# A change to a kernel

A Trainium2 kernel in raw Bass. Each change is traced through the code before it is run; then its result is given, and at the end why.

## The inputs

From the reference program:

~~~python
kernel_name = 'mk_gps_d1_gnn_r8_6ba634'
~~~

The reference program's inputs, by name, type and shape:

~~~text
x: float32 [6250, 256]
src: int32 [200000]
dst: int32 [200000]
L0_gnn_W_l: float32 [256, 256]
L0_gnn_b_l: float32 [256]
L0_gnn_W_r: float32 [256, 256]
L0_gnn_W_ln: float32 [256, 256]
L0_mix_w_qkv: float32 [256, 768]
L0_mix_b_qkv: float32 [768]
L0_mix_kln_g: float32 [32]
L0_mix_kln_b: float32 [32]
L0_mix_vln_g: float32 [32]
L0_mix_vln_b: float32 [32]
L0_mix_w1: float32 [256, 256]
L0_mix_b1: float32 [256]
L0_mix_w2: float32 [256, 256]
L0_mix_b2: float32 [256]
L0_ffn_Wr: float32 [256, 8]
L0_ffn_W1s: float32 [256, 1024]
L0_ffn_b1s: float32 [1024]
L0_ffn_W2s: float32 [1024, 256]
L0_ffn_b2s: float32 [256]
L0_ffn_W1p: float32 [8, 256, 1024]
L0_ffn_b1p: float32 [8, 1024]
L0_ffn_W2p: float32 [8, 1024, 256]
L0_ffn_b2p: float32 [8, 256]
~~~

## The kernel

This version passes the check below. Parts that the changes do not touch are left out, as marked.

~~~python
import concourse.bass as bass
from concourse import mybir
from contextlib import ExitStack
F32 = mybir.dt.float32
I16 = mybir.dt.int16
I32 = mybir.dt.int32
U32 = mybir.dt.uint32
ALU = mybir.AluOpType
ACT = mybir.ActivationFunctionType
AX = mybir.AxisListType.X
RMAX = bass.bass_isa.ReduceOp.max
IND = bass.IndirectOffsetOnAxis
ds = bass.ds
P = 128
NODES, D = 6250, 256
EDGES = 200000
NT = -(-NODES // P)
NP = NT * P
KD = D // P
U = 7
RING = 4
KT = 7
KI = -(-NT // KT)
NKV = NT
SLOT = ((0, 1), (2, 3), (4, 5), (6,))
assert KI * KT == NT
NI = -(-EDGES // (P * U * RING))
NG = NI * RING
HEADS, HC = 8, 32
NH2 = 2 * HEADS
F = 1024
KF = F // P
E, TOPK = 8, 2
AHEAD = 2
PADROWS = NP + P
AREA = NP + P
SLOTS = E * AREA + P
BOTH = 2 * P
LAG = -(-(E * (BOTH - 1) + 1) // (TOPK * P))
PICK = LAG + 2
FIRST = PICK + 1
PAIRS = NT + 1 - FIRST
REST = NT * TOPK - 2 * PAIRS
STEPS = (REST * P + E * (P - 1)) // P
STEPS += STEPS % 2
EPS = 1e-5
XCH = 7
RW = D + 2
def node_steps(eng, p_r, begin, step, plain):
    touched = eng.alloc_register("touched")
    eng.reg_mov(p_r, 0)
    def both(edges):
        with eng.If_lt(p_r, 1):
            step(0, edges, second=False)
        with eng.Else():
            step(eng.snap(p_r, min_val=1, max_val=NT - 1), edges)
        eng.reg_add(p_r, p_r, 1)
    with eng.Fori(KI, NI) as it:
        edges = begin(it)
        eng.reg_mov(touched, edges[1])
        with eng.If_lt(p_r, touched):
            both(edges)
        with eng.Else():
            plain(edges)
    p = eng.snap(p_r, min_val=0, max_val=NT - 1)
    with eng.Fori(p, NT):
        both(None)
    step(NT, None, first=False)
class Word:
    def __init__(self, eng, row, most, name="word"):
        self.eng, self.row, self.most = eng, row, most
        self.word = eng.alloc_register(name)
    def look_up(self, it):
        self.eng.reg_mov(self.word, self.eng.value_load(self.row[:, ds(NI - it, 1)], min_val=0, max_val=self.most))
    def now(self):
        return self.eng.snap(self.word, min_val=0, max_val=self.most)
class Own:
    def __init__(self, eng, sem, ready):
        self.eng, self.sem, self.ready = eng, sem, ready
        self.done = eng.alloc_register("own_done")
        eng.reg_mov(self.done, 0)
    def step(self, ins, constant_wait=False):
        ins.then_inc(self.sem, 1)
        self.eng.reg_add(self.done, self.done, 1)
        if constant_wait:
            self.eng.wait_ge(*self.ready)
        self.eng.wait_ge(self.sem, self.done)
def gps_layer(nc, x, idx, dst, wl, bl, wr, wln, wkv, bkv, wq, bq, kvg, kvb, w1, b1, w2, b2, wrt,
# ... lines 89 to 91 left out
    with ctx:
        def sb(name, shape, dt=F32):
            return ctx.enter_context(nc.sbuf_tensor(name, shape, dt))
        def pb(name, shape):
            return ctx.enter_context(nc.psum_tensor(name, shape, F32))
        def sem(name):
            return ctx.enter_context(nc.semaphore(name))
        xn_d = nc.dram_tensor("xn_d", [NKV * P, D], F32, kind="Internal").ap()
        slot_d = nc.dram_tensor("slot_d", [SLOTS, RW], F32, kind="Internal").ap()
# ... lines 101 to 152 left out
        NS = NG + 2
# ... lines 154 to 225 left out
        WIDE, SEVERAL = 2 ** RING, 4 ** RING
        names = """wts const dstin xin xn xnst aggz ext extr span own_dve
            idx0 idx1 idx2 idx3 oneh pass_ added xoneh xpass
            wk wkc kvt kvtc proj kvn sq ssq ve sd kvp kvs kvc kvcs kvm at atc bqk bqc m1 c1
            xr xnr mean tm tc sage mix1 relu g1 mix2 x2 ve2 sd2 xf xfp txf xfc lg h gl y o ost
            mx ex sel cnt pos pay sc tab
            pick taken rows rin rb dt dtc dh dgl dy dyg dw1 dw2
            bp w1p0 w1p1 w2p0 w2p1 pads tok0 tok1 bias0 bias1 xg0 xg1 yt ytc yh ygl yy yg0 yg1 scat""".split()
        S = {n: sem(f"s_{n}") for n in names}
        s_row = [sem(f"s_row{b}") for b in range(RING)]
        block = ctx.enter_context(nc.Block())
        def rows(ap, t, n=P):
            return ap[ds(t * n, n), :]
        def at_group(it, b):
            return it * -RING + (RING * NI + 1 - b)
        def at_tile(p):
            return p * -1 + (NT - 1)
# ... lines 243 to 252 left out
        WTS = 16 * len(loads)
        @block.sync
        def _(sp):
# ... lines 256 to 267 left out
            def load_idx(b, rev):
                sp.dma_start(idx_s[b][:, :], idx[ds(RING * rev + (RING - 1 - b), 1), :, :].squeeze(0)
                             ).then_inc(S[f"idx{b}"], 16)
            def next_idx(b, it, rev):
                sp.wait_ge(s_row[b], 16 * U * (it + 1))
                load_idx(b, rev)
# ... lines 274 to 281 left out
            sp.dma_start(b2p_s, b2p.unsqueeze(0).to_broadcast([P, E, D])).then_inc(S["bp"], 16)
            e_r, o_r, picks = (sp.alloc_register(n) for n in ("expert", "first_row", "picks"))
            for r in (e_r, o_r, picks):
                sp.reg_mov(r, 0)
            unpicked, unpaired = sp.alloc_register("unpicked"), sp.alloc_register("unpaired")
            sp.reg_mov(unpicked, PICK - 1)
            sp.reg_mov(unpaired, FIRST - 1)
            def look_up_pick():
                sp.reg_add(picks, picks, 1)
                sp.wait_ge(S["const"], 3)
                sp.wait_ge(S["pick"], picks)
                sp.reg_mov(e_r, sp.value_load(pick_s[0:1, 0:1], min_val=0, max_val=E - 1))
                sp.reg_mov(o_r, sp.value_load(pick_s[0:1, 1:2], min_val=0, max_val=SLOTS - BOTH))
                sp.sem_inc(S["taken"], 1)
            def load_pair(p):
# ... lines 297 to 309 left out
                sp.dma_start(w2p_s[0], w2p[ds(e, 1), :, :].squeeze(0).rearrange("(j p) d -> p j d", p=P)
                             ).then_inc(S["dw2"], 16)
            def step(p, edges, first=True, second=True):
                t, done = at_tile(p), p * -1 + NT
                if first:
# ... lines 315 to 317 left out
                if edges is not None:
                    plain(edges)
                if second and first:
                    if not isinstance(p, int):
                        with sp.If_lt(unpicked, p_r):
                            look_up_pick()
                            load_pair(p)
                if second:
                    sp.wait_ge(S["o"], p + 1)
                    sp.dma_start(rows(out, done), o_s[:, :]).then_inc(S["ost"], 16)
            rev_r = sp.alloc_register("next_rows")
            def plain(edges):
                rev = edges[0] * -1 + (NI - 1)
                sp.reg_mov(rev_r, sp.snap(rev - ((rev + 63) >> 6)))
                for b in range(RING):
                    next_idx(b, edges[0], sp.snap(rev_r, min_val=0, max_val=NI - 1))
                    if b == 0:
                        word.look_up(edges[0] + 1)
            sp.wait_ge(S["c1"], 1)
            word = Word(sp, word_s[0:1, 0, :], WIDE * NT - 1)
            word.look_up(KI)
            p_r = sp.alloc_register("tile")
            node_steps(sp, p_r, lambda it: (it, word.now() >> RING), step, plain)
            sp.wait_ge(S["tab"], 1)
            flag, turned = sp.alloc_register("flag"), sp.alloc_register("turned")
            def load_weights(h, s):
                e = sp.value_load(tabi_s[0:1, 0, ds(s, 1)], min_val=0, max_val=E - 1)
                return (lambda: sp.dma_start(w1p_s[1 - h], w1p[ds(e, 1), :, :].squeeze(0).rearrange("(k p) f -> p k f", p=P)
                                             ).then_inc(S[f"w1p{h}"], 16),
                        lambda: sp.dma_start(w2p_s[1 - h], w2p[ds(e, 1), :, :].squeeze(0).rearrange("(j p) d -> p j d", p=P)
                                             ).then_inc(S[f"w2p{h}"], 16))
            def load_rows(h, s):
                o = sp.value_load(tabi_s[0:1, 1, ds(s, 1)], min_val=0, max_val=SLOTS - P)
                sp.dma_start(xg_s[h], slot_d[ds(o, P), :]).then_inc(S[f"xg{h}"], 16)
            for load in load_weights(0, 0):
                load()
            sp.wait_ge(S["sc"], 32 * (NT + 1))
            for e in range(E):
                o = sp.value_load(pad_i[0:1, e:e + 1], min_val=0, max_val=SLOTS - P)
                sp.dma_start(slot_d[ds(o, P), :], pad_s).then_inc(S["pads"], 16)
            sp.dma_start(slot_d[SLOTS - P:SLOTS, :], pad_s).then_inc(S["pads"], 16)
            sp.wait_ge(S["pads"], 16 * (E + 1))
            for h in range(2):
                load_rows(h, h)
            sp.wait_ge(S["dh"], KF * (PAIRS + 1))
            sp.wait_ge(S["dy"], PAIRS + 1)
            for load in load_weights(1, 1):
                load()
            with sp.Fori(0, STEPS // 2) as it:
                for h in range(2):
                    s = 2 * it + h
                    o = sp.value_load(tabi_s[0:1, 1, ds(s + AHEAD, 1)], min_val=0, max_val=SLOTS - P)
                    same = sp.value_load(tabi_s[0:1, 2, ds(s + AHEAD, 1)], min_val=0, max_val=1)
                    sp.reg_mov(turned, sp.snap(s + 1))
                    sp.wait_ge(S[f"tok{h}"], it + 1)
                    sp.wait_ge(S["yt"], turned)
                    sp.dma_start(xg_s[h], slot_d[ds(o, P), :]).then_inc(S[f"xg{h}"], 16)
                    sp.reg_mov(flag, same)
                    with sp.If_lt(flag, 1):
                        first, second = load_weights(h, s + AHEAD)
                        sp.wait_ge(S["yh"], s * KF + KF)
                        first()
                        sp.wait_ge(S["yy"], s + 1)
                        second()
                    with sp.Else():
                        sp.wait_ge(S["yh"], s * KF + KF)
                        sp.dma_start(tick_s[h], w1p[0, 0:1, 0:KF]).then_inc(S[f"w1p{h}"], 16)
                        sp.dma_start(tick_s[2 + h], w1p[0, 0:1, 0:KF]).then_inc(S[f"w2p{h}"], 16)
            for h in range(2):
                sp.wait_ge(S[f"w1p{h}"], 16 * (STEPS // 2 + 1))
                sp.wait_ge(S[f"w2p{h}"], 16 * (STEPS // 2 + 1))
                sp.wait_ge(S[f"xg{h}"], 16 * (STEPS // 2 + 1))
        @block.gpsimd
        def _(pool):
            nc.gpsimd.memset(ones_s[:, :], 1.0).then_inc(S["const"], 1)
            nc.gpsimd.memset(eps_s[:, :], EPS)
            nc.gpsimd.memset(zero_s[:, :], 0.0).then_inc(S["const"], 1)
            for b in range(RING):
                last = nc.gpsimd.memset(ring[b][:, :, D:RW], 1.0)
            last.then_inc(S["const"], 1)
            pool.wait_ge(S["const"], 3)
            for i in (2, 3):
                pool.dma_start(out[NP + i * P // 4:NP + (i + 1) * P // 4, :], zero_s[0:P // 4, :]
                               ).then_inc(S["scat"], 16)
                pool.dma_start(slot_d[SLOTS - P + i:SLOTS - P + i + 1, 0:D], zero_s[0:1, :]).then_inc(S["sc"], 16)
            nc.gpsimd.memset(agg_s[:, :, :], 0.0).then_inc(S["aggz"], 1)
            pool.wait_ge(S["ext"], 1)
            nc.gpsimd.partition_all_reduce(extr_s[:, :], ext_s[:, :], P, RMAX).then_inc(S["extr"], 1)
            pool.wait_ge(S["xnst"], 16 * (NT // XCH))
            turn = pool.alloc_register("turn")
            turn16 = pool.alloc_register("turn16")
            group = pool.alloc_register("group")
            pool.reg_mov(group, 1)
            pool.reg_mov(turn16, 16)
            def gather_edges(b):
                pool.wait_ge(S["const"], 3)
                pool.wait_ge(S[f"idx{b}"], turn16)
                pool.wait_ge(S["pass_"], group)
                for u in range(U):
                    pool.indirect_dma_start(
                        out=ring[b][:, u, 0:D], out_offset=None, in_=xn_d,
                        in_offset=IND(ap=idx_s[b][:, u:u + 1], axis=0)).then_inc(s_row[b], 16)
                pool.reg_add(group, group, 1)
            def plain(edges):
                for b in range(RING):
                    gather_edges(b)
                pool.reg_add(turn16, turn16, 16)
            with pool.Fori(0, KI) as it:
                plain((it,))
            def next_edges(edges):
                word.look_up(edges[0] + 1)
                plain(edges)
            def scatter_slots():
                pool.wait_ge(S["const"], 3)
                pool.wait_ge(S["pay"], turn)
                for k in range(TOPK):
                    pool.indirect_dma_start(out=slot_d, out_offset=IND(ap=posi_s[:, k:k + 1], axis=0),
                                            in_=xfp_s[:, k, :], in_offset=None).then_inc(S["sc"], 16)
            def add_pair(h):
                pool.wait_ge(S["const"], 3)
                pool.wait_ge(S["dyg"], pairs)
                pool.wait_ge(S["scat"], pairs32)
                pool.wait_ge(S["ost"], stored)
                pool.indirect_dma_start(out=out, out_offset=IND(ap=stok2_s[:, h:h + 1], axis=0),
                                        in_=yg2_s[:, h, :], in_offset=None, compute_op=ALU.add).then_inc(S["scat"], 16)
            def step(p, edges, first=True, second=True):
                if edges is not None:
                    word.look_up(edges[0] + 1)
                for b in range(RING):
                    if edges is not None:
                        gather_edges(b)
                    if b == 1 and second:
                        with pool.If_lt(unpaired, turn):
                            pool.reg_add(pairs, pairs, 1)
                            pool.reg_add(stored, stored, 16)
                            add_pair(0)
                    if b == 2 and second:
                        with pool.If_lt(one, turn):
                            scatter_slots()
                        with pool.If_lt(unpaired, turn):
                            add_pair(1)
                            pool.reg_add(pairs32, pairs32, 32)
                if edges is not None:
                    pool.reg_add(turn16, turn16, 16)
                pool.reg_add(turn, turn, 1)
            pool.wait_ge(S["sc"], 32)
            pool.reg_mov(turn, 0)
            one = pool.alloc_register("one")
            pool.reg_mov(one, 1)
            pool.wait_ge(S["span"], 2)
            word = Word(pool, word_s[0:1, 0, :], WIDE * NT - 1)
            word.look_up(KI)
            unpaired, pairs, pairs32, stored = (pool.alloc_register(n) for n in ("unpaired", "pairs", "pairs32", "stored"))
            pool.reg_mov(unpaired, FIRST)
            pool.reg_mov(pairs, 1)
            pool.reg_mov(pairs32, 32)
            pool.reg_mov(stored, 16 * (FIRST - 2))
            p_r = pool.alloc_register("tile")
            node_steps(pool, p_r, lambda it: (it, word.now() >> RING), step, next_edges)
            scatter_slots()
            pool.wait_ge(S["ost"], 16 * NT + 16)
            pool.reg_add(pairs, pairs, 1)
            add_pair(0)
            pool.wait_ge(S["scat"], 32 * PAIRS + 16)
            add_pair(1)
            turn2 = pool.alloc_register("turn2")
            pool.reg_mov(turn2, 2)
            done16 = pool.alloc_register("done16")
            pool.reg_mov(done16, 32 * (PAIRS + 1))
            with pool.Fori(0, STEPS // 2) as it:
                for h in range(2):
                    pool.wait_ge(S["const"], 3)
                    pool.wait_ge(S[f"yg{h}"], turn2)
                    pool.wait_ge(S["scat"], done16)
                    pool.indirect_dma_start(out=out, out_offset=IND(ap=stok_s[h][:, 0:1], axis=0),
                                            in_=yg_s[h][:, :], in_offset=None, compute_op=ALU.add
                                            ).then_inc(S["scat"], 16)
                    pool.reg_add(done16, done16, 16)
                pool.reg_add(turn2, turn2, 1)
            pool.wait_ge(S["scat"], 32 * (PAIRS + 1) + 16 * STEPS)
        @block.scalar
        def _(act):
            with act.Fori(0, NT // XCH) as c:
                act.wait_ge(S["ve"], c + 1)
                nc.scalar.activation(sd_s[:, 0:XCH], ve_s[:, 0:XCH], ACT.Sqrt).then_inc(S["sd"], 1)
                act.wait_ge(S["xn"], c + 1)
                act.dma_start(xn_d[ds(c * (XCH * P), XCH * P), :].rearrange("(t p) d -> p t d", p=P),
                              x_s[:, ds(c * XCH, XCH), :]).then_inc(S["xnst"], 16)
            act.wait_ge(S["const"], 3)
            act.wait_ge(S["wts"], WTS)
            def copy_xt_kv(m):
                act.wait_ge(S["kvt"], m + 1)
                if m >= 2:
                    act.wait_ge(S["proj"], m - 1)
                nc.scalar.activation(xt_s[:, m % 2 * 2:m % 2 * 2 + 2, :], p_t[:, 0:2, :], ACT.Identity,
                                     bias=ones_s[:, 0:1]).then_inc(S["kvtc"], 1)
            def plus_one(m):
                act.wait_ge(S["kvn"], m + 1)
                if m >= 2:
                    act.wait_ge(S["kvs"], m - 1)
                nc.scalar.activation(kvp_s[m % 2].rearrange("p c s e -> p (c s e)"), kvn_s, ACT.Identity,
                                     scale=valid_s[:, m:m + 1], bias=valid_s[:, m:m + 1]).then_inc(S["kvp"], 1)
            copy_xt_kv(0)
            for m in range(NT):
                if m + 1 < NT:
                    copy_xt_kv(m + 1)
                if m:
                    plus_one(m - 1)
                act.wait_ge(S["proj"], m + 1)
                if m:
                    act.wait_ge(S["ssq"], m)
                nc.scalar.activation(sq_s, p_kv[m], ACT.Square).then_inc(S["sq"], 1)
                act.wait_ge(S["ssq"], m + 1)
                nc.scalar.activation(sd_s[:, :], ve_s[:, :], ACT.Sqrt, bias=eps_s[:, 0:1], scale=1.0 / HC
                                     ).then_inc(S["sd"], 1)
            plus_one(NT - 1)
            act.wait_ge(S["bqk"], 1)
            nc.scalar.activation(c_s[:, 0:2], p_h[1][:, 0, 0:2], ACT.Copy).then_inc(S["bqc"], 1)
            for n in ("tc", "relu", "g1"):
                act.sem_inc(S[n], 1)
            act.sem_inc(S["gl"], KF + 1)
            act.sem_inc(S["xfp"], 1)
            pairs, unpaired = act.alloc_register("pairs"), act.alloc_register("unpaired")
            act.reg_mov(pairs, 0)
            act.reg_mov(unpaired, FIRST - 1)
            def pair(between=None):
                act.reg_add(pairs, pairs, 1)
                k = act.snap(pairs, min_val=1, max_val=PAIRS)
                act.wait_ge(S["dt"], k + 1)
                nc.scalar.activation(xgt_s[:, :, :].rearrange("p k t -> p (k t)"), p_a[:, :, :].rearrange("p a b -> p (a b)"),
                                     ACT.Copy).then_inc(S["dtc"], 1)
                act.wait_ge(S["rb"], k)
                for j in range(KF):
                    if between is not None and j == KF // 2:
                        between()
                    act.wait_ge(S["dh"], k * KF + j + 1)
                    nc.scalar.activation(hid2_s[:, j, :], p_h[j % 2][:, 0:2, :].rearrange("p a b -> p (a b)"), ACT.Gelu,
                                         bias=b1_h[0][:, j:j + 1]).then_inc(S["dgl"], 1)
            def step(p, edges, first=True, second=True):
                def gelus(*js):
                    for j in js if second else ():
                        act.wait_ge(S["h"], p * KF + j + 1)
                        nc.scalar.activation(hid_s[:, j, :], p_h[(j + 1) % 2][:, 0, :], ACT.Gelu,
                                             bias=b1s_s[:, j:j + 1]).then_inc(S["gl"], 1)
                def exps():
                    act.wait_ge(S["mx"], p)
                    nc.scalar.activation(rv_s[:, 1:2], rv_s[:, 0:1], ACT.Exp).then_inc(S["ex"], 1)
                def keep_xf():
                    act.wait_ge(S["xf"], p)
                    act.wait_ge(S["sc"], 32 * p)
                    for k in range(TOPK):
                        r = nc.scalar.activation(xfp_s[:, k, 0:D], xf_s[:, :], ACT.Copy)
                    r.then_inc(S["xfp"], 1)
                nc.scalar.activation(warm_s[:, :], zero_s[:, 0:1], ACT.Gelu)
                if second:
                    act.wait_ge(S["txf"], p)
                    act.wait_ge(S["y"], p)
                    nc.scalar.activation(xft_s[:, :, :], p_t[:, 0:2, :], ACT.Copy).then_inc(S["xfc"], 1)
                    if not first:
                        keep_xf()
                    if not isinstance(p, int):
                        with act.If_lt(unpaired, p_r):
                            pair()
                    elif p >= FIRST:
                        pair(exps)
                gelus(0, 1)
                if first:
                    act.wait_ge(S["tm"], p + 1)
                    act.wait_ge(S["mix2"], p + 1)
                    nc.scalar.activation(xt_s[:, :, :], p_t[:, :, :], ACT.Copy).then_inc(S["tc"], 1)
# ... lines 588 to 600 left out
                gelus(5)
                if second and first:
                    keep_xf()
                gelus(6)
                if edges is not None:
                    word.look_up(edges[0] + 1)
                gelus(7)
                if second and first:
                    exps()
                if first:
# ... lines 611 to 614 left out
            word.look_up(KI)
            p_r = act.alloc_register("tile")
            node_steps(act, p_r, lambda it: (it, word.now() >> RING), step, lambda edges: word.look_up(edges[0] + 1))
            act.sem_inc(S["ygl"], 2)
            def copy_xt(s, h):
                act.wait_ge(S["yt"], s + 1)
                nc.scalar.activation(yxt_s[h], p_t[:, 0:KD, :], ACT.Copy).then_inc(S["ytc"], 1)
# ... lines 622 to 633 left out
        def _(dve):
            V = nc.vector
            own = Own(dve, S["own_dve"], (S["const"], 3))
            for n in ("x2", "o", "pos", "pay", "yg0", "yg1", "rin", "taken", "dyg"):
                dve.sem_inc(S[n], 1)
            dve.wait_ge(S["dstin"], 16)
            def pads_first(to):
                V.tensor_copy(to[:, 0:2 * U], dst32_s[:, NG * U:])
                return V.tensor_copy(to[:, 2 * U:], dst32_s[:, 0:NG * U])
# ... lines 643 to 675 left out
            def group_of(row, b):
                return row[0:1, RING + 1 - b:][:, 0:RING * (NI - 1) + 1:RING]
# ... lines 678 to 687 left out
            def pack(row, total, spare, terms):
                terms = [(group_of(source, b + shift), float(first * base ** b))
                         for source, shift, first, base in terms for b in range(RING)]
                for i, (part, factor) in enumerate(terms):
                    to = word_s[:, row, 1:] if i == len(terms) - 1 else spare
                    own.step(V.scalar_tensor_tensor(out=to, in0=part, scalar=factor, in1=total,
                                                    op0=ALU.mult, op1=ALU.add))
                    total, spare = spare, total
# ... lines 696 to 701 left out
            V.memset(word_s[:, :, 0:1], 0.0).then_inc(S["span"], 1)
            xq = dve.alloc_register("extra_dve")
            dve.reg_mov(xq, 1)
            dve.wait_ge(S["span"], 2)
            dve.wait_ge(S["aggz"], 1)
            def hot(g, b, t=None):
                out, rows = onehot[:, b % 2, :, :], iota_s[:, :].unsqueeze(1).to_broadcast([P, U, P])
                to = (row_s if t is None else dst_s)[:, ds(g * U, U)].unsqueeze(2).to_broadcast([P, U, P])
                if t is None:
                    return V.tensor_tensor(out, to, rows, ALU.is_equal)
                return V.scalar_tensor_tensor(out=out, in0=to, scalar=tcol_s[:, ds(t, 1)], in1=rows,
                                              op0=ALU.subtract, op1=ALU.is_equal)
            def add(b, t):
                a = agg_s[:, ds(t, 1), :]
                return V.tensor_tensor(a, a, p_agg[b % 2].unsqueeze(1), ALU.add)
            wide = dve.alloc_register("wide_dve")
            several = [dve.alloc_register(f"several{i}") for i in range(2)]
            last_r = dve.alloc_register("last_tile")
            word = Word(dve, word_s[0:1, 1, :], SEVERAL * NT - 1)
            tiles = Word(dve, word_s[0:1, 2, :], 64 ** RING - 1, "last_tiles")
            def look_up(it):
                word.look_up(it)
                tiles.look_up(it)
            def begin(it):
                bits = word.now()
                return it, bits >> (2 * RING), bits, tiles.now(), [dve.snap(last_r, min_val=0, max_val=NT - 1)]
            def extra(g, b, hi):
                lo = dve.value_load(span_s[0:1, ds(g + NS, 1)], min_val=0, max_val=NT - 1)
                with dve.Fori(lo, hi) as t:
                    t = dve.snap(t, min_val=0, max_val=NT - 1)
                    hot(g, b, t).then_inc(S["xoneh"], 1)
                    dve.wait_ge(S["const"], 3)
                    dve.wait_ge(S["xpass"], xq)
                    own.step(add(b, t))
                    dve.reg_add(xq, xq, 1)
            def prepare(edges, b, later=False):
                state(edges, b)
                if b > 1:
                    narrow(edges, b)
                if not later:
                    prepare_rest(edges, b)
            def state(edges, b):
                it, _, bits, tiles, last = edges
                dve.reg_mov(several[b % 2], (bits >> (RING + b - 1)) & 1)
                last.append(dve.snap((tiles >> (6 * (b - 1))) & 63).with_bounds(min_val=0, max_val=NT - 1))
                if b == RING:
                    dve.reg_mov(last_r, last[b])
            def narrow(edges, b):
                it, _, bits, tiles, last = edges
                dve.reg_mov(wide, (bits >> (b - 1)) & 1)
                with dve.If_eq(wide, 0):
                    hot(at_group(it, b), b).then_inc(S["oneh"], 1)
            def prepare_rest(edges, b):
                g = at_group(edges[0], b)
                dve.reg_mov(wide, (edges[2] >> (b - 1)) & 1)
                with dve.If_eq(wide, 1):
                    extra(g, b, edges[4][b])
                    hot(g, b, edges[4][b]).then_inc(S["oneh"], 1)
            def prepare_next(g):
                dve.reg_mov(wide, word.word)
                dve.reg_mov(wide, dve.snap(wide, min_val=0, max_val=SEVERAL * NT - 1) & 1)
                with dve.If_eq(wide, 0):
                    hot(g, 1).then_inc(S["oneh"], 1)
# ... lines 765 to 768 left out
                def ready():
                    dve.wait_ge(S["const"], 3)
                    dve.wait_ge(S["pass_"], g + RING + 1)
                    dve.wait_ge(S["added"], g + 1)
# ... lines 773 to 798 left out
            def squares(m):
                dve.wait_ge(S["sq"], m + 1)
                V.tensor_reduce(ve_s[:, :], sq_s.rearrange("p (g c) -> p g c", c=HC), AX, ALU.add
                                ).then_inc(S["ssq"], 1)
            def scale(m):
                dve.wait_ge(S["sd"], m + NT // XCH + 1)
                own.step(V.reciprocal(rs_s[:, :], sd_s[:, :]))
                if m:
                    dve.wait_ge(S["kvp"], m)
                V.tensor_tensor(kvn_s.rearrange("p (g c) -> p g c", c=HC), p_kv[m].rearrange("p (g c) -> p g c", c=HC),
                                rs_s[:, :].unsqueeze(2).to_broadcast([P, NH2, HC]), ALU.mult).then_inc(S["kvn"], 1)
# ... lines 810 to 813 left out
            dve.reg_mov(several[0], lo)
            with dve.If_lt(several[0], last_r):
                extra(start, 0, hi)
            dve.reg_mov(several[0], 0)
# ... lines 818 to 844 left out
            own.step(V.tensor_copy(cur, base_s[0:1, :]), True)
            pairs, picks, e_next, e_now = (dve.alloc_register(n) for n in ("pairs", "picks", "expert_next", "expert_now"))
            unpicked, unpaired = dve.alloc_register("unpicked"), dve.alloc_register("unpaired")
            for r, v in ((pairs, 0), (picks, 0), (e_next, 0), (e_now, 0), (unpicked, PICK - 1), (unpaired, FIRST - 1)):
                dve.reg_mov(r, v)
            def pair_in():
                dve.reg_add(pairs, pairs, 1)
                dve.reg_mov(e_now, e_next)
                k = dve.snap(pairs, min_val=1, max_val=PAIRS)
                dve.wait_ge(S["const"], 3)
                dve.wait_ge(S["rows"], 16 * k)
                dve.wait_ge(S["scat"], 32 * k)
                V.tensor_copy(stok2_s[:, :], rows2_s[:, :, D:D + 1].squeeze(2).bitcast(I32))
                own.step(V.tensor_copy(gate2_s[:, :], rows2_s[:, :, D + 1:RW].squeeze(2)))
                dve.sem_inc(S["rin"], 1)
            def next_bias():
                e = dve.snap(e_next, min_val=0, max_val=E - 1)
                dve.wait_ge(S["const"], 3)
                dve.wait_ge(S["bp"], 32)
                V.tensor_copy(b1_h[0][:, :], b1p_s[:, ds(e, 1), :].squeeze(1)).then_inc(S["rb"], 1)
            def pick(p):
                dve.reg_add(picks, picks, 1)
                k = dve.snap(picks, min_val=1, max_val=PAIRS)
                dve.wait_ge(S["const"], 3)
# ... lines 869 to 881 left out
            def pair_out():
                k = dve.snap(pairs, min_val=1, max_val=PAIRS)
                e = dve.snap(e_now, min_val=0, max_val=E - 1)
                dve.wait_ge(S["const"], 3)
                dve.wait_ge(S["dy"], k + 1)
                for h in range(2):
                    i = V.tensor_tensor(yg2_s[:, h, :], p_y[:, h, :], b2p_s[:, ds(e, 1), :].squeeze(1), ALU.add)
                own.step(i)
                for h in range(2):
                    i = V.tensor_scalar(yg2_s[:, h, :], yg2_s[:, h, :], gate2_s[:, h:h + 1], None, ALU.mult)
                i.then_inc(S["dyg"], 1)
# ... lines 893 to 895 left out
            def by_head(a):
                return a.rearrange("p (h e) -> p h e", e=HC)
# ... lines 898 to 935 left out
            def mean(p, edges):
                t = at_tile(p)
                dve.wait_ge(S["added"], NG + 1 if edges is None else RING * edges[0] + 1)
                own.step(V.tensor_scalar(c_s[:, 0:1], agg_s[:, ds(t, 1), D:D + 1].squeeze(1), 1.0, None, ALU.max))
                own.step(V.reciprocal(c_s[:, 1:2], c_s[:, 0:1]))
                V.tensor_scalar(mean_s[:, :], agg_s[:, ds(t, 1), 0:D].squeeze(1), c_s[:, 1:2], None, ALU.mult
                                ).then_inc(S["mean"], 1)
            def choose(p):
                dve.wait_ge(S["lg"], p)
                own.step(V.tensor_copy(rt_s[:, 1, :], p_c[:, 0, 0:E]), True)
                own.step(V.max(rt_s[:, 2, :], rt_s[:, 1, :]), True)
                own.step(V.max_index(ri_s[:, :], rt_s[:, 2, :], rt_s[:, 1, :]))
                dve.wait_ge(S["ex"], p)
                V.tensor_tensor(rv_s[:, 0:1], rt_s[:, 2, 1:2], rt_s[:, 2, 0:1], ALU.subtract).then_inc(S["mx"], 1)
                own.step(V.tensor_copy(rv_s[:, 6:8], ri_s[:, 0:2]))
                own.step(V.tensor_tensor(oh_s[:, :, :], iota_s[:, 0:E].unsqueeze(1).to_broadcast([P, TOPK, E]),
                                         rv_s[:, 6:8].unsqueeze(2).to_broadcast([P, TOPK, E]), ALU.is_equal))
                V.tensor_tensor(sel_s[:, :], oh_s[:, 0, :], oh_s[:, 1, :], ALU.add).then_inc(S["sel"], 1)
            def position(p):
                dve.wait_ge(S["cnt"], p)
                own.step(V.tensor_tensor(rt_s[:, 3, :], p_c[:, 0, E:2 * E], base_s[:, :], ALU.add))
                own.step(V.tensor_copy(seen, base_s[0:1, :]))
                V.tensor_tensor(base_s[:, :], p_c[:, 0, 2 * E:3 * E], base_s[:, :], ALU.add).then_inc(S["pos"], 1)
                own.step(V.tensor_tensor(ohp_s[:, :, :], oh_s[:, :, :],
                                         rt_s[:, 3, :].unsqueeze(1).to_broadcast([P, TOPK, E]), ALU.mult))
                own.step(V.tensor_reduce(rv_s[:, 8:10], ohp_s[:, :, :], AX, ALU.add), True)
            def payload(p):
                dve.wait_ge(S["ex"], p + 1)
                own.step(V.tensor_scalar(rv_s[:, 4:5], rv_s[:, 1:2], 1.0, None, ALU.add))
                own.step(V.reciprocal(rv_s[:, 5:6], rv_s[:, 4:5]))
                dve.wait_ge(S["sc"], 32 * p)
                V.tensor_copy(posi_s[:, :], rv_s[:, 8:10])
                V.tensor_scalar(xfp_s[:, :, D:D + 1].squeeze(2).bitcast(I32), tcol_s[:, NT:NT + 1].to_broadcast([P, TOPK]),
                                tcol_s[:, ds(p * -1 + NT, 1)], None, ALU.add)
                V.tensor_copy(xfp_s[:, 0, D + 1:RW], rv_s[:, 5:6])
                V.tensor_tensor(xfp_s[:, 1, D + 1:RW], rv_s[:, 5:6], rv_s[:, 1:2], ALU.mult
                                ).then_inc(S["pay"], 1)
            def gnn_mix(p):
                dve.wait_ge(S["xr"], 16 * p + 16)
                dve.wait_ge(S["xnr"], 16 * p + 16)
                own.step(V.tensor_tensor(t3_s[:, :], xnr_s[:, :], b2_s[:, :], ALU.add))
                dve.wait_ge(S["mix2"], p + 2)
                V.tensor_tensor(t4_s[:, :], p_mix, t3_s[:, :], ALU.add)
                own.step(V.tensor_tensor(t1_s[:, :], p_gnn, xnr_s[:, :], ALU.add))
                own.step(V.scalar_tensor_tensor(out=t2_s[:, :], in0=t1_s[:, :], scalar=0.0, in1=xr_s[:, :],
                                                op0=ALU.max, op1=ALU.add))
            def shared_out(p):
                own.step(V.tensor_tensor(t3_s[:, :], x2_s[:, :], b2s_s[:, :], ALU.add))
                dve.wait_ge(S["y"], p + 1)
                dve.wait_ge(S["ost"], 16 * p)
                V.tensor_tensor(o_s[:, :], p_y[:, 0, :], t3_s[:, :], ALU.add).then_inc(S["o"], 1)
            def normalise(p):
                V.tensor_tensor(x2_s[:, :], t2_s[:, :], t4_s[:, :], ALU.add).then_inc(S["x2"], 1)
                dve.wait_ge(S["const"], 3)
                dve.wait_ge(S["x2"], p + 2)
                own.step(V.bn_stats(st_s[:, 0, :], x2_s[:, :]), True)
                own.step(V.bn_aggr(mv_s[:, 0, :], st_s[:, 0, :]))
                V.tensor_scalar(ve_s[:, 0:1], mv_s[:, 0, 1:2], EPS, None, ALU.add).then_inc(S["ve2"], 1)
                dve.wait_ge(S["sd2"], p + 1)
                own.step(V.reciprocal(rs_s[:, 0:1], sd_s[:, 0:1]))
                dve.wait_ge(S["xfp"], p + 1)
                V.tensor_scalar(xf_s[:, :], x2_s[:, :], mv_s[:, 0, 0:1], rs_s[:, 0:1], ALU.subtract, ALU.mult
                                ).then_inc(S["xf"], 1)
            def tables():
# ... lines 1000 to 1031 left out
                V.tensor_scalar(tabi_s[:, 1, :], tabf_s[:, 4, :], float(SLOTS - P), None, ALU.add).then_inc(S["tab"], 1)
            def step(p, edges, first=True, second=True):
                summing = edges is not None
                def paired(part, least, after):
                    if not isinstance(p, int):
                        with dve.If_lt(least, p_r):
                            part()
                    elif p >= after:
                        part()
# ... lines 1041 to 1045 left out
                if first:
                    mean(p, edges)
                if second:
                    paired(pair_in, unpaired, FIRST)
                if second and not first:
                    choose(p)
                    position(p)
# ... lines 1053 to 1057 left out
                if summing:
                    prepare_rest(edges, 1)
                if second:
                    choose(p)
                    if first:
                        paired(lambda: pick(p), unpicked, PICK)
                if summing:
                    finish(edges, 1)
                    state(edges, 3)
                    narrow(edges, 3)
                if second:
                    paired(pair_out, unpaired, FIRST)
                    position(p)
                if summing:
# ... lines 1072 to 1076 left out
                if first:
                    gnn_mix(p)
                if second:
                    shared_out(p)
                if first:
                    normalise(p)
                if summing:
                    prepare_rest(edges, 4)
                    finish(edges, 3)
                    prepare_next(at_group(edges[0], RING + 1))
                if second and first:
                    paired(next_bias, unpicked, PICK)
                if second:
                    payload(p)
            def plain(edges):
                prepare(edges, 1)
                for b in range(RING):
                    finish(edges, b)
                    if b + 2 <= RING:
                        prepare(edges, b + 2)
                    if b == 1:
                        look_up(edges[0] + 1)
                prepare_next(at_group(edges[0], RING + 1))
            dve.sem_inc(S["ex"], 1)
            p_r = dve.alloc_register("tile")
            node_steps(dve, p_r, begin, step, plain)
            def rows_in(h, s, n):
                dve.wait_ge(S["const"], 3)
                dve.wait_ge(S[f"xg{h}"], 16 * n)
                dve.wait_ge(S[f"yg{h}"], n)
                e = dve.value_load(tabi_s[0:1, 0, ds(s, 1)], min_val=0, max_val=E - 1)
                own.step(V.tensor_copy(gate_s[h][:, :], xg_s[h][:, D + 1:RW]), True)
                own.step(V.tensor_scalar(gb2_s[h], b2p_s[:, ds(e, 1), :].squeeze(1), gate_s[h][:, :], None, ALU.mult),
                         True)
                V.tensor_copy(b1_h[h][:, :], b1p_s[:, ds(e, 1), :].squeeze(1)).then_inc(S[f"bias{h}"], 1)
# ... lines 1112 to 1126 left out
        def _(pe):
# ... lines 1128 to 1131 left out
            pe.sem_inc(S["pass_"], RING)
            xq = pe.alloc_register("extra_pe")
            pe.reg_mov(xq, 1)
            wide = pe.alloc_register("wide_pe")
            def sums(b):
                for u in range(U):
                    m = mm(p_agg[b % 2], onehot[:, b % 2, u, :], ring[b][:, u, :], start=u == 0, stop=u == U - 1)
                return m
            word = Word(pe, word_s[0:1, 0, :], WIDE * NT - 1)
            def begin(it):
                bits = word.now()
                return it, bits >> RING, bits
            def aggregate(edges, b):
# ... lines 1145 to 1148 left out
                with pe.If_eq(wide, 1):
                    hi = pe.value_load(span_s[0:1, ds(at_group(it, b), 1)], min_val=0, max_val=NT - 1)
                    lo = pe.value_load(span_s[0:1, ds(at_group(it, b) + NS, 1)], min_val=0, max_val=NT - 1)
                    with pe.Fori(lo, hi):
                        pe.wait_ge(S["const"], 3)
                        pe.wait_ge(S["xoneh"], xq)
                        sums(b).then_inc(S["xpass"], 1)
                        pe.reg_add(xq, xq, 1)
                pe.wait_ge(S["oneh"], g + 1)
                sums(b).then_inc(S["pass_"], 1)
                if b == 0:
                    word.look_up(it + 1)
            def transpose(to, of):
                return nc.tensor.transpose(to, of, id_s[:, :])
            def turn_x(m):
                if m:
                    pe.wait_ge(S["kvtc"], m)
                for k in range(KD):
                    t = transpose(p_t[:, k, :], x_s[:, m, k * P:(k + 1) * P])
                t.then_inc(S["kvt"], 1)
            def project(m):
                pe.wait_ge(S["kvtc"], m + 1)
                if m >= 3:
                    pe.wait_ge(S["kvn"], m - 2)
                for k in range(KD):
                    p = mm(p_kv[m], xt_s[:, m % 2 * 2 + k, :], wkv_s[:, k, :].rearrange("p (s c e) -> p c s e", s=2, c=KD),
                           start=k == 0, stop=k == KD - 1)
                p.then_inc(S["proj"], 1)
            def k_v(m):
                pe.wait_ge(S["kvp"], m + 1)
                for c in range(KD):
                    t = mm(p_y[:, c, 0:P], kvp_s[m % 2][:, c, 0, :], kvp_s[m % 2][:, c, 1, :], start=False, stop=False,
                           skip_group_check=True)
                t.then_inc(S["kvs"], 1)
# ... lines 1183 to 1236 left out
            pe.sem_inc(S["dh"], KF)
            pairs, unpaired = pe.alloc_register("pairs"), pe.alloc_register("unpaired")
            pe.reg_mov(pairs, 0)
            pe.reg_mov(unpaired, FIRST - 1)
            pe.wait_ge(S["c1"], 1)
            def transpose_xf(p):
                pe.wait_ge(S["xf"], p)
                pe.wait_ge(S["tc"], p + 1)
                for k in range(KD):
                    m = transpose(p_t[:, k, :], xf_s[:, k * P:(k + 1) * P])
                m.then_inc(S["txf"], 1)
            def transpose_xn_mean(p):
                pe.wait_ge(S["xnr"], 16 * p + 16)
                pe.wait_ge(S["mean"], p + 1)
                pe.wait_ge(S["tc"], p + 1)
                for k in range(KD):
                    transpose(p_t[:, k, :], xnr_s[:, k * P:(k + 1) * P])
                for k in range(KD):
                    m = transpose(p_t[:, 2 + k, :], mean_s[:, k * P:(k + 1) * P])
                m.then_inc(S["tm"], 1)
            def logits(p):
                pe.wait_ge(S["xfc"], p)
                pe.wait_ge(S["pos"], p)
                for k in range(KD):
                    m = mm(p_c[:, 0, 0:E], xft_s[:, k, :], wrt_s[:, k, :], start=k == 0, stop=k == KD - 1)
                m.then_inc(S["lg"], 1)
            def sage(p):
                pe.wait_ge(S["tc"], p + 2)
                pe.wait_ge(S["x2"], p + 1)
                for j in range(KD):
                    for k in range(KD):
                        mm(p_a[:, j, :], wl_s[:, k, j * P:(j + 1) * P], xt_s[:, 2 + k, :], start=k == 0, stop=False)
                    for k in range(KD):
                        m = mm(p_a[:, j, :], wr_s[:, k, j * P:(j + 1) * P], xt_s[:, k, :], start=False, stop=k == KD - 1)
                m.then_inc(S["sage"], 1)
            def mix_hidden(p, second):
                if second:
                    pe.wait_ge(S["pos"], p + 1)
                for j in range(KD):
                    for k in range(KD):
                        m = mm(p_c[:, 1, j * P:(j + 1) * P], m1_s[:, k, j * P:(j + 1) * P], xt_s[:, k, :],
                               start=k == 0, stop=k == KD - 1)
                m.then_inc(S["mix1"], 1)
            def gnn(p):
                pe.wait_ge(S["relu"], p + 2)
                for j in range(KD):
                    mm(p_gnn, act_s[:, j, :], wln_s[:, j, :], start=j == 0, stop=j == KD - 1)
            def mix(p):
                pe.wait_ge(S["g1"], p + 2)
                for j in range(KD):
                    m = mm(p_mix, act_s[:, 2 + j, :], w2_s[:, j, :], start=j == 0, stop=j == KD - 1)
                m.then_inc(S["mix2"], 1)
            def shared_up(p, j):
                if j >= 2:
                    pe.wait_ge(S["gl"], p * KF + j)
                for k in range(KD):
                    m = mm(p_h[(j + 1) % 2][:, 0, :], w1s_s[:, k, j * P:(j + 1) * P], xft_s[:, k, :],
                           start=k == 0, stop=k == KD - 1)
                m.then_inc(S["h"], 1)
            def shared_down(p, j):
                pe.wait_ge(S["gl"], p * KF + j + 2)
                m = mm(p_y[:, 0, :], hid_s[:, j, :], w2s_s[:, j, :], start=j == 0, stop=j == KF - 1)
                if j == KF - 1:
                    m.then_inc(S["y"], 1)
            def pair_no():
                return pe.snap(pairs, min_val=0, max_val=PAIRS - 1)
            def pair_rows(p):
                pe.wait_ge(S["rows"], 16 * pair_no() + 16)
                pe.wait_ge(S["x2"], p + 1)
                for h in range(2):
                    for k in range(KD):
                        m = transpose(p_a[:, 2 * k + h, :], rows2_s[:, h, k * P:(k + 1) * P])
                m.then_inc(S["dt"], 1)
            def pair_up(j):
                d = pair_no()
                if j == 0:
                    pe.wait_ge(S["dtc"], d + 1)
                    pe.wait_ge(S["dw1"], 16 * d + 16)
                if j >= 2:
                    pe.wait_ge(S["dgl"], d * KF + (j - 1))
                for c in range(KD):
                    m = mm(p_h[j % 2][:, 0:2, :].rearrange("p a b -> p (a b)"), w1p_s[0][:, c, j * P:(j + 1) * P], xgt_s[:, c, :],
                           start=c == 0, stop=c == KD - 1)
                m.then_inc(S["dh"], 1)
            def pair_down(p, j):
                d = pair_no()
                if j == 0:
                    pe.wait_ge(S["dw2"], 16 * d + 16)
                    pe.wait_ge(S["o"], p)
                pe.wait_ge(S["dgl"], d * KF + (j + 1))
                for h in range(2):
                    m = mm(p_y[:, h, :], hid2_s[:, j, h * P:(h + 1) * P], w2p_s[0][:, j, :],
                           start=j == 0 and h == 0, stop=j == KF - 1, skip_group_check=True)
                if j == KF - 1:
                    m.then_inc(S["dy"], 1)
            def step(p, edges, first=True, second=True):
                def sum_group(b):
                    if edges is not None:
                        aggregate(edges, b)
                def count():
                    pe.wait_ge(S["sel"], p)
                    mm(p_c[:, 0, E:2 * E], triu_s[:, :], sel_s[:, :], start=True, stop=True)
                    mm(p_c[:, 0, 2 * E:3 * E], ones_s[:, :], sel_s[:, :], start=True, stop=True
                       ).then_inc(S["cnt"], 1)
                def first_half():
                    pair_rows(p)
                    logits(p)
                    pair_up(0)
                    pair_up(1)
                    if not first:
                        count()
                    for j in range(KF // 2):
                        pair_down(p, j)
                        pair_up(j + 2)
                def second_half():
                    for j in range(KF // 2, KF):
                        pair_down(p, j)
                        if j + 2 < KF:
                            pair_up(j + 2)
                    pe.reg_add(pairs, pairs, 1)
                sum_group(0)
                if second:
                    transpose_xf(p)
                    if not isinstance(p, int):
                        with pe.If_lt(unpaired, p_r):
                            first_half()
                        with pe.Else():
# ... lines 1364 to 1368 left out
                sum_group(1)
                if second:
                    if not isinstance(p, int):
                        with pe.If_lt(unpaired, p_r):
                            second_half()
                    elif p >= FIRST:
# ... lines 1375 to 1380 left out
                if first:
                    transpose_xn_mean(p)
                if second:
                    pe.wait_ge(S["o"], p)
                    pe.wait_ge(S["dyg"], pe.snap(pairs, min_val=0, max_val=PAIRS) + 1)
                for j in range(KF):
                    if second:
                        shared_down(p, j)
                        if j + 2 < KF:
                            shared_up(p, j + 2)
                    if j == 1 and first:
                        sage(p)
                    if j == 2 and first:
                        mix_hidden(p, second)
                    if j == 3 and first:
                        gnn(p)
                    if j == 4 and first:
                        mix(p)
                sum_group(3)
            def plain(edges):
                for b in range(RING):
                    aggregate(edges, b)
            p_r = pe.alloc_register("tile")
            node_steps(pe, p_r, begin, step, plain)
            pe.wait_ge(S["o"], NT + 1)
            pe.wait_ge(S["added"], NG + 1)
            def transposes(s, h, n):
                pe.wait_ge(S[f"xg{h}"], 16 * n)
                for k in range(KD):
                    m = transpose(p_t[:, k, :], xg_s[h][:, k * P:(k + 1) * P])
                m.then_inc(S["yt"], 1)
            def up(s, h, j):
                pe.wait_ge(S["ygl"], s * KF + j + 1)
                for k in range(KD):
                    m = mm(p_h[j % 2][:, 0, :], w1p_s[1 - h][:, k, j * P:(j + 1) * P], yxt_s[h][:, k, :],
                           start=k == 0, stop=k == KD - 1)
                m.then_inc(S["yh"], 1)
            def ready(s, h, n):
                pe.wait_ge(S["ytc"], s + 1)
                pe.wait_ge(S[f"w1p{h}"], 16 * n)
# ... lines 1421 to 1443 left out
_WEIGHTS = ["wl", "bl", "wr", "wln", "wkv", "bkv", "wq", "bq", "kvg", "kvb", "w1", "b1", "w2", "b2", "wrt",
            "w1s", "b1s", "w2s", "b2s", "w1p", "b1p", "w2p", "b2p"]
_CONSTS = ["ident", "triu", "valid", "iota", "tcol", "eoff", "hmask", "slot0"]
def kernel(**inputs):
# ... lines 1448 to 1451 left out
    def by_rows(w):
        return w.reshape(w.shape[0] // P, P, -1).transpose(1, 0, 2)
    def column(b):
        return b.reshape(-1, P).T
    def wide(b):
        return np.broadcast_to(b.reshape(1, -1), (P, b.size))
# ... lines 1458 to 1497 left out
    for name in ["x", "idx", "dst"] + _WEIGHTS + _CONSTS:
        arr = np.ascontiguousarray(a[name])
        arrays[f"in_{name}"] = arr
        args[name] = nc.dram_tensor(f"in_{name}", arr.shape, mybir.dt.from_np(arr.dtype), kind="ExternalInput").ap()
    out = nc.dram_tensor("out_rows", (PADROWS, D), F32, kind="ExternalOutput").ap()
# ... lines 1503 to 1506 left out
~~~

## The check

Each version is built for the chip and then run in the instruction-level simulator with its race detector on. The run must end, and the outputs must be finite and agree with the reference within bounds. A version can fail by a data race, a semaphore race, a deadlock, NaN or inf, wrong values, a read of memory that it has not written, or a refusal by the build. The simulator fills memory that was never written with NaN and refuses most reads of bytes that still belong to an earlier tile.

## Change 1, to the kernel above

~~~diff
--- before.py
+++ after.py
@@ -429,10 +429,11 @@
                 plain(edges)
             def scatter_slots():
                 pool.wait_ge(S["const"], 3)
-                pool.wait_ge(S["pay"], turn)
+                pool.wait_ge(S["pay"], paid)
                 for k in range(TOPK):
                     pool.indirect_dma_start(out=slot_d, out_offset=IND(ap=posi_s[:, k:k + 1], axis=0),
                                             in_=xfp_s[:, k, :], in_offset=None).then_inc(S["sc"], 16)
+                pool.reg_add(paid, paid, 1)
             def add_pair(h):
                 pool.wait_ge(S["const"], 3)
                 pool.wait_ge(S["dyg"], pairs)
@@ -446,24 +447,24 @@
                 for b in range(RING):
                     if edges is not None:
                         gather_edges(b)
+                    if b == 0 and second:
+                        with pool.If_lt(two, turn):
+                            scatter_slots()
                     if b == 1 and second:
                         with pool.If_lt(unpaired, turn):
                             pool.reg_add(pairs, pairs, 1)
                             pool.reg_add(stored, stored, 16)
-                            add_pair(0)
-                    if b == 2 and second:
-                        with pool.If_lt(one, turn):
-                            scatter_slots()
-                        with pool.If_lt(unpaired, turn):
-                            add_pair(1)
+                            for h in range(2):
+                                add_pair(h)
                             pool.reg_add(pairs32, pairs32, 32)
                 if edges is not None:
                     pool.reg_add(turn16, turn16, 16)
                 pool.reg_add(turn, turn, 1)
             pool.wait_ge(S["sc"], 32)
             pool.reg_mov(turn, 0)
-            one = pool.alloc_register("one")
-            pool.reg_mov(one, 1)
+            two, paid = pool.alloc_register("two"), pool.alloc_register("paid")
+            pool.reg_mov(two, 2)
+            pool.reg_mov(paid, 2)
             pool.wait_ge(S["span"], 2)
             word = Word(pool, word_s[0:1, 0, :], WIDE * NT - 1)
             word.look_up(KI)
@@ -474,7 +475,8 @@
             pool.reg_mov(stored, 16 * (FIRST - 2))
             p_r = pool.alloc_register("tile")
             node_steps(pool, p_r, lambda it: (it, word.now() >> RING), step, next_edges)
-            scatter_slots()
+            for _ in range(2):
+                scatter_slots()
             pool.wait_ge(S["ost"], 16 * NT + 16)
             pool.reg_add(pairs, pairs, 1)
             add_pair(0)
~~~

### Trace

1. The diff, in order.
- `scatter_slots` waits for `S["pay"] >= paid` instead of `turn`, and adds one to `paid` after its two DMAs (reads `posi_s` and `xfp_s`, writes `slot_d`, increments `sc` by 32).
- In pool's `step`, the scatter moves from `b == 2` under `one < turn` to `b == 0` under `two < turn`. It follows `gather_edges(0)`.
- Both `add_pair` calls now sit at `b == 1`, still sharing `pairs`, `pairs32` and `stored`.
- Register `one` goes. `two` = 2 and `paid` = 2 arrive.
- After `node_steps`, `scatter_slots()` runs twice instead of once.

2. Constants. NT = 49, NI = ceil(200000/3584) = 56, KI = 7, LAG = ceil(2041/256) = 8, PICK = 10, FIRST = 11, PAIRS = 39, STEPS = 28. `node_steps` has 49 iterations (7 to 55), then the `Fori(p, NT)` without edges, then step 49.

3. Do the scatter counts still match? DVE adds one to `pay` at the start, and payload(p) brings it to p+1.
- Before: steps 2 to 49 scatter payloads 1 to 48, and the tail scatters payload 49.
- After: turn 3 waits for `pay >= 2`, payload 1. Turn 20 waits for 19, payload 18. Turn 49 waits for 48, payload 47. The tail waits for 49 and 50, payloads 48 and 49.
- That is 47 + 2 = 49 scatters, with `sc` ending at 32 + 32·49 = 1600 = 32·(NT+1), which SP's wait needs. The count closes.

4. Can `xfp_s` or `posi_s` be overwritten before the later scatter reads them? ACT's `keep_xf` has `act.wait_ge(S["sc"], 32 * p)` and DVE's `payload` has `dve.wait_ge(S["sc"], 32 * p)`. The initial 32 plus p-1 scatters make 32p, so payload p-1 must have been fully scattered. No overwrite is possible. The same waits now depend on a scatter that pool issues in step p+1.

5. `add_pair`. At turn 12, `pairs` = 2, `stored` = 144 + 16 = 160 and `pairs32` = 32. The first call waits for `scat >= 32`, which the two initial 16s meet. The second waits for the same 32.
- The two accumulating DMAs could already be in flight together in the old form, since `pairs32` advanced only after both. The move therefore brings no new overlap between them.
- Nothing but two gathers and a scatter to `slot_d` separated them before. The waits on `dyg` and `ost` concern DVE step p-1 and SP step p-3, as before.

6. Consecutive steps p (iteration i) and p+1 (iteration i+1): does the late scatter block anything in a circle? `keep_xf(p)` needs payload p-1's scatter at pool step p+1, behind `gather_edges(0)` of group 4(i+1).
- PE starts `pass_` at 4, and gather of group n waits for `pass_ >= n+1`. So groups up to n-4 = 4i must be summed.
- PE's `sum_group(0)` of step p comes first in that step, ahead of the shared expert. The index wait is met by SP's `plain(edges)`, ahead of its `S["o"]` wait.
- For p=2, `sc >= 64` comes from payload 1 at turn 3. The printed waits form no cycle here.

7. What if an iteration without a tile step lies between steps p and p+1? `node_steps` takes `plain(edges)` when `p_r` is not below `touched`. Pool then runs `next_edges`, which gathers four groups and scatters nothing. Payload p-1 therefore stays unscattered through the whole plain iteration i+1.

8. The plain iteration on pool. Group 4(i+1)+3 waits for `pass_ >= 4(i+1)+4`. With four given at the start, groups 0 to 4i+3 must be summed, so PE's `sum_group(3)` of step p must be done.
- In PE's `step`, `sum_group(3)` stands after the loop over `j`. That loop contains `shared_down(p, 7)`, which waits for `S["gl"] >= p*KF + 9`.
- With ACT's initial KF+1 = 9 and 8 per earlier step from step 1 on, that needs `gelus(7)` of step p.
- ACT issues in order `gelus(5)`, `keep_xf()`, `gelus(6)`, `gelus(7)`. `keep_xf` waits for `sc >= 32p`.
- That value needs payload p-1's scatter, which pool reaches only in step p+1, after this plain iteration.
- The circle is pool gather → PE `sum_group(3)` → ACT `gelus(7)` → ACT `keep_xf` → `sc` → pool step p+1. It holds for every p ≥ 2 followed by a plain iteration. In the old code step p itself scattered payload p-1 at `b == 2`, behind gathers needing only the previous iteration's groups, so that circle was absent.

9. Does a plain iteration occur? Had all 49 iterations taken a step, step 48 would be taken in iteration 55, needing `touched` = 49 there. The last iteration still holds up to 3584 edges against about 4096 per tile, so the last tile is unfinished.
- The estimate 0.875·it gives 42 for it=48 and 42.875 for it=49. With p = it-7 = 42 at it=49, `42 < 42` fails, so plain runs. If the random count gives 41 at it=48, plain runs there with p=41.
- The packing of the word is left out, so the exact iteration is not certain. Its use as the count of finished tiles is required by `mean`, which reads `agg_s` for the tile after only the earlier groups.
- A plain iteration confined to before step 2 would need `touched` below 2 after 7 iterations, against about 6 here.

10. Would the expected place avoid the circle? Take step 41 at iteration 48 and plain at 49. Pool's gather of group 199 needs `pass_ >= 200`, so groups through 195 must be summed. PE waits for `gl` in step 41 before group 195. ACT waits for `sc >= 1312`, payload 40. Pool has scattered through payload 39 at turn 41, giving 1280. The missing 32 can come only from turn 42, behind group 199. No other engine increments `sc`.

11. Remaining places. In the tail, step 49 on ACT and DVE needs `sc >= 1568`, payload 48. Pool's first tail scatter waits for `pay >= 49`, met by DVE step 48, so the tail closes. `load_pair`'s waits are left out; they can only lengthen waiting on SP and cannot break the circle.

12. Weighing. Counts, buffer reuse and the tail hold. The late scatter makes step p depend on pool step p+1, and a plain iteration between them closes a cycle whatever the timing. The forecast is a hang near the end of the edge loop. Any remaining doubt rests on the left-out word packing and edge distribution.

Verdict before the run: it deadlocks (chance of passing: 7 in 100).

### Result

The version deadlocked.

~~~text
DeadlockException: Deadlock detected!
simulate(): machine quiescent with 11 timeline(s) still parked — deadlock:
  Core 0: PE waits for ACT, ACT waits for PL, PL waits for PE.
  The program has branches, so an instruction said to be still to come may never run.
  Core 0: PE is stuck at I-12729 (Matmult, kernel.py:1300): s_gl (Sem160) is 383 and must be >= 384. ACT I-2381 (Activation, kernel.py:562) adds 1 on each pass of its loop, and ACT is stuck in that loop at I-2417; 23 more instructions would add to it.
  Core 0: ACT is stuck at I-2417 (Activation, kernel.py:571): s_sc (Sem170) is 1472 and must be >= 1504. PL I-1312 (DMACopy, kernel.py:434) adds 16 on each pass of its loop, and PL is stuck in that loop at I-1519; 9 more instructions would add to it.
  Core 0: PL is stuck at I-1519 (RegisterMove, just before kernel.py:417): s_pass_ (Sem116) is 223 and must be >= 224. PE I-11967 (Matmult, kernel.py:1140) adds 1 on each pass of its loop, and PE is stuck in that loop at I-12729; 11 more instructions would add to it.
  Core 0: SP is stuck at I-13877 (FusedRegOps, just before kernel.py:327): s_o (Sem162) is 47 and must be >= 48. DVE I-8179 (TensorTensor, kernel.py:988) adds 1 on each pass of its loop, and DVE is stuck in that loop at I-8178; 2 more instructions would add to it.
  Core 
~~~

## Trying a fix

Step 8 holds: at p=47, PE needs gl 384 (383), ACT's keep_xf needs sc 1504 (1472), Pool's plain gather needs pass_ 224 (223). A repair must scatter payload 46 before those gathers; next_edges can, and paid < turn then prevents a second count.

~~~diff
--- before.py
+++ after.py
@@ -427,4 +427,6 @@
             def next_edges(edges):
                 word.look_up(edges[0] + 1)
+                with pool.If_lt(paid, turn):
+                    scatter_slots()
                 plain(edges)
             def scatter_slots():
@@ -449,5 +451,5 @@
                         gather_edges(b)
                     if b == 0 and second:
-                        with pool.If_lt(two, turn):
+                        with pool.If_lt(paid, turn):
                             scatter_slots()
                     if b == 1 and second:
@@ -463,6 +465,5 @@
             pool.wait_ge(S["sc"], 32)
             pool.reg_mov(turn, 0)
-            two, paid = pool.alloc_register("two"), pool.alloc_register("paid")
-            pool.reg_mov(two, 2)
+            paid = pool.alloc_register("paid")
             pool.reg_mov(paid, 2)
             pool.wait_ge(S["span"], 2)
~~~

After step 47, paid is 47 and turn 48, so the plain iteration scatters payload 46, already signalled by DVE step 46, and sc reaches 1504. Step 48 then skips and step 49 scatters payload 47, leaving paid at 49 for the two tail calls. The total stays 49. Remaining risks are the left-out load_pair wait and a race near the tail that the deadlock hid; neither looks likely. Chance of passing: 87 in 100.

The patched version passed the check.

The run confirms that the scatter in `next_edges` removes the circle and that the counts close; the patched version was not run on a chip. The patch cures the fault and keeps the later scatter in `step`. In a plain iteration it gives up the place behind the first gather: the wait on `pay` now precedes all four. Behind `gather_edges(0)` would also do. No run tested the changed guard in `step` alone.

## Why change 1 failed

The deciding rule comes from the code: each engine's stream runs in order, and the waits close a circle. No checker rule is involved, so a chip would hang too (not run). Before the change, step p itself scattered payload p-1 at `b == 2`, so a following plain iteration owed nothing to `keep_xf`.

The trace in hindsight. The forecast was right, and steps 7 and 8 decided it with the true circle.

- Step 9 is false: "`42 < 42` fails, so plain runs" at it=49. The message puts p=47 in iteration 54, so iterations 7 to 54 all took a step and the first plain one is 55. The estimate rested on the left-out word packing and on an even spread of the edges.
- Step 10's example inherits this. The real groups are 223 and 219.
- Step 8 names the wait of `shared_down(p, 7)`. PE was parked one wait before it, in `shared_down(47, 6)`, where 47·8 + 8 = 384. That wait needs `gelus(6)`, which also stands behind `keep_xf`, so the circle is the same.
- Step 5 is false in "two gathers and a scatter": one `gather_edges(2)` call, seven DMAs, stood there with the scatter.

The first result settles the doubt whether a plain iteration follows a tile step, and the pass of the patched version fits this circle as the cause.

To carry over. When a semaphore-producing action is moved into the next iteration of a loop with two branches, look at the other branch too. If it holds a wait that depends on the consumer, an action still owed must be performed before that wait. Check also that the total count still closes.
